# Pacing the weight-piece DMA stream on the sync queue with waits on the landing of earlier pieces

A Trainium2 kernel in raw Bass, reviewed for correctness before it was run.

## The reference

~~~python
import numpy as np
import jax
import jax.numpy as jnp
def _softmax(x, axis=-1):
    return jax.nn.softmax(x, axis=axis)
def _gelu(x):
    return jax.nn.gelu(x, approximate=True)
def _silu(x):
    return jax.nn.silu(x)
def _sigmoid(x):
    return jax.nn.sigmoid(x)
def _layernorm(x, axis=-1, eps=1e-05):
    m = jnp.mean(x, axis=axis, keepdims=True)
    v = jnp.var(x, axis=axis, keepdims=True)
    return (x - m) / jnp.sqrt(v + eps)
def _scatter_add(tgt, idx, src, axis=0):
    return tgt.at[idx].add(src)
def _segment_sum(src, seg, n):
    return jax.ops.segment_sum(src, seg, n)
kernel_name = 'mk_gnn_preln_d2_gnn_r32_db7d26'
def setup_inputs(seed: int=0):
    np.random.seed(seed)
    _w = jnp.asarray
    def _rec_inputs():
        import jax
        import jax.numpy as jnp
        _gk = jax.random.key(seed)
        x = -0.0005963 + 1.001 * jax.random.normal(jax.random.fold_in(_gk, 1), (96, 1024), jnp.float32)
        _s = jax.random.randint(jax.random.fold_in(_gk, 2), (768,), 0, 96, jnp.int32)
        _d = jax.random.randint(jax.random.fold_in(_gk, 3), (768,), 0, 96, jnp.int32)
        _loop = jnp.arange(96, dtype=jnp.int32)
        src = jnp.concatenate([_s, _d, _loop])
        dst = jnp.concatenate([_d, _s, _loop])
        _o = jnp.argsort(dst, stable=True)
        src = src[_o]
        dst = dst[_o]
        edge_type_5 = jax.random.randint(jax.random.fold_in(_gk, 12), (1632,), 0, 5, jnp.int32)
        edge_type_8 = jax.random.randint(jax.random.fold_in(_gk, 13), (1632,), 0, 8, jnp.int32)
        return (x, src, dst, edge_type_5, edge_type_8)
    x, src, dst, edge_type_5, edge_type_8 = _rec_inputs()
    def _L0_gnn_setup():
        import jax, jax.numpy as jnp
        import numpy as np
        N = 96
        E = 3072
        IN_F = 1024
        OUT_F = 1024
        H = 16
        D = OUT_F // H
        NUM_ETYPES = 4
        def _build_mask(edge_index, edge_type, edge_type_weights, dtype):
            src, dst = (edge_index[0], edge_index[1])
            w = jax.nn.softplus(edge_type_weights)
            mask = jnp.full((N, N), -jnp.inf, dtype=dtype)
            mask = mask.at[src, dst].set(w[edge_type - 1])
            diag = jnp.diagonal(mask)
            idx = jnp.arange(N)
            mask = mask.at[idx, idx].set(jnp.where(jnp.isneginf(diag), w[3], diag))
            return mask
        key = jax.random.key(seed)
        ks = jax.random.split(key, 20)
        p = lambda k, shape: jax.random.normal(k, shape, dtype=jnp.float32) * 0.02
        return {'x': jax.random.normal(ks[0], (N, IN_F), dtype=jnp.float32), 'edge_index': jax.random.randint(ks[1], (2, E), 0, N), 'edge_type': jax.random.randint(ks[2], (E,), 1, NUM_ETYPES + 1), 'edge_type_weights': jnp.ones((NUM_ETYPES,), jnp.float32) + 0.1 * jax.random.normal(ks[3], (NUM_ETYPES,), dtype=jnp.float32), 'wq': p(ks[4], (OUT_F, IN_F)), 'bq': p(ks[5], (OUT_F,)), 'wk': p(ks[6], (OUT_F, IN_F)), 'bk': p(ks[7], (OUT_F,)), 'wv': p(ks[8], (OUT_F, IN_F)), 'bv': p(ks[9], (OUT_F,)), 'wiq': p(ks[10], (OUT_F, OUT_F)), 'biq': p(ks[11], (OUT_F,)), 'wik': p(ks[12], (OUT_F, OUT_F)), 'bik': p(ks[13], (OUT_F,)), 'wiv': p(ks[14], (OUT_F, OUT_F)), 'biv': p(ks[15], (OUT_F,)), 'wo': p(ks[16], (OUT_F, OUT_F)), 'bo': p(ks[17], (OUT_F,))}
    _L0_gnn_all = _L0_gnn_setup()
    _L0_gnn_in = {k: v for k, v in _L0_gnn_all.items() if k in ('edge_type_weights', 'wq', 'bq', 'wk', 'bk', 'wv', 'bv', 'wiq', 'biq', 'wik', 'bik', 'wiv', 'biv', 'wo', 'bo')}
    del _L0_gnn_all
    def _L1_gnn_setup():
        import jax, jax.numpy as jnp
        import numpy as np
        N, D, R, E = (10000, 1024, 8, 2500)
        def _rgcn(x, edge_index, edge_type, weight, root, bias):
            src, dst = (edge_index[0], edge_index[1])
            msgs = x[src]
            out = x @ root + bias
            n = x.shape[0]
            for r in range(weight.shape[0]):
                mask = (edge_type == r).astype(x.dtype)
                sums = jax.ops.segment_sum(msgs * mask[:, None], dst, num_segments=n)
                cnt = jax.ops.segment_sum(mask, dst, num_segments=n)
                mean = sums / jnp.maximum(cnt, 1.0)[:, None]
                out = out + mean @ weight[r]
            return out
        key = jax.random.key(seed)
        ks = jax.random.split(key, 8)
        s = 1.0 / np.sqrt(D)
        x = jax.random.normal(ks[0], (N, D), dtype=jnp.float32)
        edge_index = jax.random.randint(ks[1], (2, E), 0, N, dtype=jnp.int64)
        edge_type = jax.random.randint(ks[2], (E,), 0, R, dtype=jnp.int64)
        weight = jax.random.normal(ks[3], (R, D, D), dtype=jnp.float32) * s
        root = jax.random.normal(ks[4], (D, D), dtype=jnp.float32) * s
        bias = jnp.zeros((D,), dtype=jnp.float32)
        w_gate = jax.random.normal(ks[5], (2 * D, D), dtype=jnp.float32) * (1.0 / np.sqrt(2 * D))
        b_gate = jnp.zeros((D,), dtype=jnp.float32)
        return {'x': x, 'edge_index': edge_index, 'edge_type': edge_type, 'weight': weight, 'root': root, 'bias': bias, 'w_gate': w_gate, 'b_gate': b_gate}
    _L1_gnn_all = _L1_gnn_setup()
    _L1_gnn_in = {k: v for k, v in _L1_gnn_all.items() if k in ('weight', 'root', 'bias', 'w_gate', 'b_gate')}
    del _L1_gnn_all
    return {'x': x, 'src': src, 'dst': dst, 'edge_type_5': edge_type_5, 'edge_type_8': edge_type_8, 'L0_gnn_edge_type_weights': _L0_gnn_in['edge_type_weights'], 'L0_gnn_wq': _L0_gnn_in['wq'], 'L0_gnn_bq': _L0_gnn_in['bq'], 'L0_gnn_wk': _L0_gnn_in['wk'], 'L0_gnn_bk': _L0_gnn_in['bk'], 'L0_gnn_wv': _L0_gnn_in['wv'], 'L0_gnn_bv': _L0_gnn_in['bv'], 'L0_gnn_wiq': _L0_gnn_in['wiq'], 'L0_gnn_biq': _L0_gnn_in['biq'], 'L0_gnn_wik': _L0_gnn_in['wik'], 'L0_gnn_bik': _L0_gnn_in['bik'], 'L0_gnn_wiv': _L0_gnn_in['wiv'], 'L0_gnn_biv': _L0_gnn_in['biv'], 'L0_gnn_wo': _L0_gnn_in['wo'], 'L0_gnn_bo': _L0_gnn_in['bo'], 'L1_gnn_weight': _L1_gnn_in['weight'], 'L1_gnn_root': _L1_gnn_in['root'], 'L1_gnn_bias': _L1_gnn_in['bias'], 'L1_gnn_w_gate': _L1_gnn_in['w_gate'], 'L1_gnn_b_gate': _L1_gnn_in['b_gate']}
def reference(x, src, dst, edge_type_5, edge_type_8, L0_gnn_edge_type_weights, L0_gnn_wq, L0_gnn_bq, L0_gnn_wk, L0_gnn_bk, L0_gnn_wv, L0_gnn_bv, L0_gnn_wiq, L0_gnn_biq, L0_gnn_wik, L0_gnn_bik, L0_gnn_wiv, L0_gnn_biv, L0_gnn_wo, L0_gnn_bo, L1_gnn_weight, L1_gnn_root, L1_gnn_bias, L1_gnn_w_gate, L1_gnn_b_gate):
    import jax
    import jax.numpy as jnp
    def _L0_gnn_ref(x, edge_index, edge_type, edge_type_weights, wq, bq, wk, bk, wv, bv, wiq, biq, wik, bik, wiv, biv, wo, bo):
        import jax, jax.numpy as jnp
        import numpy as np
        N = 96
        E = 3072
        IN_F = 1024
        OUT_F = 1024
        H = 16
        D = OUT_F // H
        NUM_ETYPES = 4
        def _build_mask(edge_index, edge_type, edge_type_weights, dtype):
            src, dst = (edge_index[0], edge_index[1])
            w = jax.nn.softplus(edge_type_weights)
            mask = jnp.full((N, N), -jnp.inf, dtype=dtype)
            mask = mask.at[src, dst].set(w[edge_type - 1])
            diag = jnp.diagonal(mask)
            idx = jnp.arange(N)
            mask = mask.at[idx, idx].set(jnp.where(jnp.isneginf(diag), w[3], diag))
            return mask
        q = x @ wq.T + bq
        k = x @ wk.T + bk
        v = x @ wv.T + bv
        q2 = (q @ wiq.T + biq).reshape(N, H, D).transpose(1, 0, 2)
        k2 = (k @ wik.T + bik).reshape(N, H, D).transpose(1, 0, 2)
        v2 = (v @ wiv.T + biv).reshape(N, H, D).transpose(1, 0, 2)
        mask = _build_mask(edge_index, edge_type, edge_type_weights, x.dtype)
        scale = 1.0 / np.sqrt(D).astype(np.float32)
        scores = jnp.einsum('hnd,hmd->hnm', q2, k2) * scale + mask[None]
        attn = jax.nn.softmax(scores, axis=-1)
        out = jnp.einsum('hnm,hmd->hnd', attn, v2)
        out = out.transpose(1, 0, 2).reshape(N, OUT_F)
        return out @ wo.T + bo
    def _L1_gnn_ref(x, edge_index, edge_type, weight, root, bias, w_gate, b_gate):
        import jax, jax.numpy as jnp
        import numpy as np
        N, D, R, E = (10000, 1024, 8, 2500)
        def _rgcn(x, edge_index, edge_type, weight, root, bias):
            src, dst = (edge_index[0], edge_index[1])
            msgs = x[src]
            out = x @ root + bias
            n = x.shape[0]
            for r in range(weight.shape[0]):
                mask = (edge_type == r).astype(x.dtype)
                sums = jax.ops.segment_sum(msgs * mask[:, None], dst, num_segments=n)
                cnt = jax.ops.segment_sum(mask, dst, num_segments=n)
                mean = sums / jnp.maximum(cnt, 1.0)[:, None]
                out = out + mean @ weight[r]
            return out
        u = _rgcn(x, edge_index, edge_type, weight, root, bias)
        z = jnp.concatenate([u, x], axis=1) @ w_gate + b_gate
        h = jnp.tanh(u) * z + x * (1.0 - z)
        return h
    edge_index = jnp.stack([src, dst])
    h = jnp.maximum(_layernorm(x, axis=-1), 0.0)
    x = x + _L0_gnn_ref(h, edge_index, edge_type_5, L0_gnn_edge_type_weights, L0_gnn_wq, L0_gnn_bq, L0_gnn_wk, L0_gnn_bk, L0_gnn_wv, L0_gnn_bv, L0_gnn_wiq, L0_gnn_biq, L0_gnn_wik, L0_gnn_bik, L0_gnn_wiv, L0_gnn_biv, L0_gnn_wo, L0_gnn_bo)
    h = jnp.maximum(_layernorm(x, axis=-1), 0.0)
    x = x + _L1_gnn_ref(h, edge_index, edge_type_8, L1_gnn_weight, L1_gnn_root, L1_gnn_bias, L1_gnn_w_gate, L1_gnn_b_gate)
    return x
_drawn_inputs = setup_inputs
def setup_inputs(seed=0):
    import zlib
    import numpy as np
    out = dict(_drawn_inputs(seed))
    spreads = {'L1_gnn_bias': (0.0, 0.1), 'L1_gnn_b_gate': (0.0, 0.1)}
    factors = {'L0_gnn_edge_type_weights': 60.599,
     'L0_gnn_wq': 8.0,
     'L0_gnn_bq': 8.0,
     'L0_gnn_wk': 8.0,
     'L0_gnn_bk': 64.0,
     'L0_gnn_bv': 5.727,
     'L0_gnn_wiq': 8.0,
     'L0_gnn_biq': 42.425,
     'L0_gnn_wik': 8.0,
     'L0_gnn_bik': 64.0,
     'L0_gnn_biv': 3.573}
    for name, (base, spread) in spreads.items():
        noise = np.random.default_rng([zlib.crc32(name.encode()), seed]).standard_normal(out[name].shape)
        drawn = base * np.exp(spread * noise) if base else spread * noise
        out[name] = jnp.asarray(drawn.astype(out[name].dtype))
    for name, factor in factors.items():
        out[name] = (out[name] * factor).astype(out[name].dtype)
    return out
~~~

## The kernel before

This version passed the check below.

Parts that the change does not touch are left out, as marked.

~~~python
from contextlib import ExitStack
import numpy as np
import concourse.bass as bass
from concourse import mybir
F32 = mybir.dt.float32
F32R = mybir.dt.float32r
F16 = mybir.dt.float16
I32 = mybir.dt.int32
ALU = mybir.AluOpType
ACT = mybir.ActivationFunctionType
AX = mybir.AxisListType
P = 128
LN_EPS = 1e-5
NO_EDGE = -1e30
WQ, WK, WIQ, WIK, WV, WIV, WO, ROOT, REL0 = range(9)
RELATIONS = 8
WG_X, WG_U = REL0 + RELATIONS, REL0 + RELATIONS + 1
PIECES = 4
SEQUENCE = [WQ, WK, WIQ, WIK, WV, WIV, WO, ROOT, WG_X, *range(REL0, REL0 + RELATIONS), WG_U]
KINDS = [0, 2, 1, 3]
KINDS_WIV = [0, 1, 2, 3]
SLOTS = 10
PACK = 2048
def kind_of(n):
    return (KINDS_WIV if SEQUENCE[n // PIECES] == WIV else KINDS)[n % PIECES]
def transfers(n):
    if n == 0:
        return [slice(0, P)]
    return [slice(j, P, 4) for j in range(4)]
def landed(n):
    return 16 * sum(len(transfers(i)) for i in range(n % SLOTS, n + 1, SLOTS))
B_Q, B_K, B_IQ, B_IK, B_V, B_IV, B_O, B_U, B_Z = range(9)
TAKEN = [WQ, WK, WIQ, WIK, WV, WIV, WO, REL0 + RELATIONS - 1]
def gnn_kernel(nc, x, weights, biases, edge_columns, edge_rows, type_weights, out):
    N, D = x.shape
    C = D // P
    HALF = D // 2
    CH = C // 2
    R = RELATIONS
    HEADS = 16
    HD = D // HEADS
    HH = HEADS // 2
    HQ = HH // 2
    EP = edge_columns.shape[0]
    EC = edge_columns.shape[1] // 4
    E = EP * EC
    BANK_CHUNKS = EC // 4
    SCALE = float(HD) ** -0.5
    N_PIECES = PIECES * len(SEQUENCE)
    TW = N * CH
    NB = biases.shape[0]
    assert D == 1024 and N % 32 == 0 and N <= P and EC == 16 and EP <= P
    assert weights.shape[0] == N_PIECES
    assert E < PACK and R == 8
    with ExitStack() as ctx:
        def sb(name, shape, dt=F32):
            return ctx.enter_context(nc.sbuf_tensor(name, shape, dt))
        def sem(name):
            return ctx.enter_context(nc.semaphore(name))
        raw = sb("raw", [P, SLOTS, CH * HALF])
        x_sb = sb("x_sb", [N, D])
        rows = sb("rows", [N, D])
        v2 = sb("v2", [P, D])
        out_rows = sb("out_rows", [N, D])
        hT = sb("hT", [P, C * N])
        qT = sb("qT", [P, C * N])
        kT = sb("kT", [P, C * N])
        q2T = sb("q2T", [P, C * N])
        k2T = sb("k2T", [P, C * N])
        xT = sb("xT", [P, C * N])
        uT = sb("uT", [P, C * N])
        gateT = sb("gateT", [P, C * N])
        baseT = sb("baseT", [P, C * N])
        outT = sb("outT", [P, C * N])
        mean = sb("mean", [P, C, R * N])
        centredT, squareT, h2T = qT, q2T, kT
        chunk_sum = k2T[:, 0:4 * N].rearrange("p (t n) -> p t n", n=N)
        x1_diag, x1_scale = k2T[0:N, 4 * N:5 * N], k2T[:, 5 * N:6 * N]
        inv_width = sb("inv_width", [P, HD])
        rT = uT
        scale_diag, scale_all = k2T[0:N, 0:N], k2T[:, N:2 * N]
        attn = sb("attn", [N, HEADS * N])
        attnT = sb("attnT", [N, HEADS * N])
        msgs = [sb(f"msgs_{s}", [N, D], F32R) for s in ("high", "low")]
        counts = sb("counts", [N, R * N], F32R)
        per_count = sb("per_count", [P, R * N])
        packed = sb("packed", [N, TW], I32)
        packed_low = sb("packed_low", [N, TW], I32)
        packed_high = sb("packed_high", [N, TW], I32)
        bias_rows = sb("bias_rows", [NB * C, P])
        bias_cols = sb("bias_cols", [P, NB * C])
        ident = sb("ident", [P, P])
        ones = sb("ones", [P, P], F32R)
        pow_args = sb("pow_args", [N, 2])
        stats = sb("stats", [N, 2, 6])
        ones_f = sb("ones_f", [N, P])
        moments = sb("moments", [N, 4])
        row_max = sb("row_max", [N, HEADS])
        row_sum = sb("row_sum", [N, HEADS])
        row_inv = sb("row_inv", [N, HEADS])
        edge_i = sb("edge_i", [EP, 4 * EC], I32)
        edge_f = sb("edge_f", [EP, 4 * EC])
        edge_tmp = sb("edge_tmp", [EP, 8 * EC])
        KEY_ROWS = 3 * 32 + 2
        key_mul = sb("key_mul", [KEY_ROWS, EP], F16)
        node_iota = sb("node_iota", [EP, TW], F16)
        src_hot = sb("src_hot", [EP, EC, N], F16)
        dst_hot = sb("dst_hot", [EP, EC, N], F16)
        base_i = sb("base_i", [EP, EC], I32)
        tw_in = sb("tw_in", [N, 4])
        tw = sb("tw", [N, 16])
        mask = sb("mask", [N, N])
        mask_t = sb("mask_t", [N, 4, N])
        code_i = sb("code_i", [N, N], I32)
        code_f = sb("code_f", [N, N])
        code_m = sb("code_m", [N, 2, N])
        row_i = mean[0:KEY_ROWS, :, :].rearrange("p c n -> p (c n)").bitcast(I32)[:, 0:E // 4]
        row_h = gateT[0:KEY_ROWS, :].bitcast(F16)[:, 0:E // 4]
        iota_i = per_count[0:EP, 0:TW].bitcast(I32)
        same_key = v2[0:EP, :].bitcast(F16)[:, 0:EC * EP].rearrange("p (c e) -> p c e", e=EP)
        rel_hot = mean[0:EP, :, :].rearrange("p c n -> p (c n)").bitcast(F16)[:, 0:EC * TW]\
            .rearrange("p (e n) -> p e n", n=TW)
        acc = [ctx.enter_context(nc.psum_tensor(f"acc{i}", [P, 2, HALF], F32)) for i in range(2)]
        turn = ctx.enter_context(nc.psum_tensor("turn", [P, 2, HALF], F32))
        side = ctx.enter_context(nc.psum_tensor("side", [P, 2, HALF], F32))
        x_landed = [sem(f"x_landed{b}") for b in range(2)]
        bias_landed = sem("bias_landed")
        rows_landed = sem("rows_landed")
        edges_landed = sem("edges_landed")
        types_landed = sem("types_landed")
        raw_landed = [sem(f"raw_landed{s}") for s in range(SLOTS)]
        out_landed = sem("out_landed")
        piece_used = sem("piece_used")
        consts_ready = sem("consts_ready")
        vec = sem("vec")
        pool = sem("pool")
        x_turned = sem("x_turned")
        x_biased = sem("x_biased")
        bias_turned = sem("bias_turned")
        bias_ready = sem("bias_ready")
        moments_ready = sem("moments_ready")
        scale_ready = sem("scale_ready")
        diag_ready = sem("diag_ready")
        scale_shown = sem("scale_shown")
        scale_taken = sem("scale_taken")
        h_scaled = sem("h_scaled")
        normed = sem("normed")
        h_turned = sem("h_turned")
        h_ready = sem("h_ready")
        taken = sem("taken")
        edges_ready = sem("edges_ready")
        row_ready = sem("row_ready")
        rows_cleared = sem("rows_cleared")
        iota_made = sem("iota_made")
        iota_ready = sem("iota_ready")
        keys_shown = sem("keys_shown")
        keys_compared = sem("keys_compared")
        same_masked = sem("same_masked")
        dup_found = sem("dup_found")
        code_ready = sem("code_ready")
        src_hot_ready = sem("src_hot_ready")
        dst_equal = sem("dst_equal")
        dst_hot_ready = sem("dst_hot_ready")
        rel_hot_ready = sem("rel_hot_ready")
        codes_shown = sem("codes_shown")
        codes_taken = sem("codes_taken")
        code_decoded = sem("code_decoded")
        type_w_ready = sem("type_w_ready")
        soft = sem("soft")
        mask_ready = sem("mask_ready")
        counted = sem("counted")
        counts_split = sem("counts_split")
        counts_taken = sem("counts_taken")
        totals_shown = sem("totals_shown")
        totals_taken = sem("totals_taken")
        per_count_ready = sem("per_count_ready")
        scores_shown = sem("scores_shown")
        scores_taken = sem("scores_taken")
        max_ready = sem("max_ready")
        shifted = sem("shifted")
        exp_ready = sem("exp_ready")
        inv_ready = sem("inv_ready")
        probs_ready = sem("probs_ready")
        attn_turned = sem("attn_turned")
        v2_turned = sem("v2_turned")
        v2_ready = sem("v2_ready")
        mixed = sem("mixed")
        mix_ready = sem("mix_ready")
        rows_turned = sem("rows_turned")
        chunks_summed = sem("chunks_summed")
        mean_shown = sem("mean_shown")
        centred = sem("centred")
        r_ready = sem("r_ready")
        squared = sem("squared")
        squares_summed = sem("squares_summed")
        var_shown = sem("var_shown")
        var_ready = sem("var_ready")
        x1_diag_ready = sem("x1_diag_ready")
        x1_scale_shown = sem("x1_scale_shown")
        h2_ready = sem("h2_ready")
        root_taken = sem("root_taken")
        msgs_high = sem("msgs_high")
        msgs_low = sem("msgs_low")
        sums_shown = sem("sums_shown")
        mean_ready = sem("mean_ready")
        sums_taken = sem("sums_taken")
        mean_later = sem("mean_later")
        tanh_ready = sem("tanh_ready")
        gate_ready = sem("gate_ready")
        z_taken = sem("z_taken")
        z_shown = sem("z_shown")
        out_made = sem("out_made")
        out_turned = sem("out_turned")
        out_ready = sem("out_ready")
        out_first = sem("out_first")
        out_last = sem("out_last")
        def edges(k):
            return edge_f[:, k * EC:(k + 1) * EC]
        src_f, dst_f, type5_f, type8_f = (edges(k) for k in range(4))
        tmp = [edge_tmp[:, k * EC:(k + 1) * EC] for k in range(8)]
        key_f, rel_key_f, code_e, base_f, dup_f, zero_f, rel_step_f, upper_f = tmp
        def first_piece(m):
            return PIECES * SEQUENCE.index(m)
        def done_at(m, b):
            return first_piece(m) + (2 + 2 * b if m == WIV else 3 + b)
        def taken_at(m, b):
            return 2 * TAKEN.index(m) + b + 1
        def bank(t, b):
            return t[:, b, 0:TW]
        def half(t, b):
            return t[:, b * TW:(b + 1) * TW]
        def cols(t, b):
            return t[:, b * HALF:(b + 1) * HALF]
        def fourth(t, q):
            return t[:, q * D // 4:(q + 1) * D // 4]
        def h_turn(q):
            return (turn, acc[1])[q // 2][:, q % 2, 0:2 * N]
        def by_chunk(ap):
            return ap.rearrange("p (c n) -> p c n", n=N)
        def bias_of(m, b):
            at = m * C + b * CH
            return bias_cols[:, at:at + CH].rearrange("p (c a) -> p c a", a=1).to_broadcast([P, CH, N])
        block = ctx.enter_context(nc.Block())
        @block.sync
        def _(sp):
            def fetch(n):
                where = PIECES * SEQUENCE[n // PIECES] + kind_of(n)
                if n >= SLOTS:
                    sp.wait_ge(piece_used, n - SLOTS + 1)
                for part in transfers(n):
                    sp.dma_start(raw[part, n % SLOTS, :], weights[where, part]).then_inc(raw_landed[n % SLOTS], 16)
            sp.dma_start(cols(x_sb, 0), cols(x, 0)).then_inc(x_landed[0], 16)
            for n in range(N_PIECES):
                fetch(n)
            sp.wait_ge(out_first, 2)
            sp.dma_start(cols(out, 0), cols(out_rows, 0)).then_inc(out_landed, 16)
            sp.wait_ge(out_last, 1)
            sp.dma_start(out[:, D - P:D], out_rows[:, D - P:D]).then_inc(out_landed, 16)
            sp.wait_ge(out_landed, 48)
        @block.gpsimd
        def _(gp):
            own = [0]
            def step(ins):
                own[0] += 1
                ins.then_inc(pool, 1)
                gp.wait_ge(pool, own[0])
            gp.memset(row_i, 0).then_inc(rows_cleared, 1)
            step(gp.memset(ident[:, :], 0.0))
            gp.affine_select(out=ident[:, :], in_=ident[:, :], compare_op=ALU.not_equal, fill=1.0, base=0,
                             pattern=[[-1, P]], channel_multiplier=1).then_inc(consts_ready, 1)
            gp.memset(ones[:, :].bitcast(F32), 1.0).then_inc(consts_ready, 1)
            gp.memset(ones_f[:, :], 1.0).then_inc(consts_ready, 1)
            gp.memset(inv_width[:, :], 1.0 / D).then_inc(consts_ready, 1)
            gp.memset(pow_args[:, 0:1], LN_EPS).then_inc(consts_ready, 1)
            gp.memset(pow_args[:, 1:2], -0.5).then_inc(consts_ready, 1)
            gp.iota(iota_i, [[1, TW]], base=0, channel_multiplier=0).then_inc(iota_made, 1)
            gp.wait_ge(consts_ready, 6)
            def inverse_root():
                gp.tensor_tensor(moments[:, 3:4], moments[:, 2:3], pow_args[:, 1:2],
                                 ALU.pow).then_inc(scale_ready, 1)
            gp.wait_ge(moments_ready, 1)
            step(gp.tensor_tensor(moments[:, 2:3], moments[:, 1:2], pow_args[:, 0:1], ALU.add))
            inverse_root()
            step(gp.memset(key_mul[:, :], 1.0))
            for q in range(1, 4):
                step(gp.memset(key_mul[32 * q:32 * q + 1, :], float(N)))
            gp.memset(key_mul[0:1, :], float(N)).then_inc(edges_ready, 1)
            gp.wait_ge(edges_landed, 16)
            step(gp.tensor_copy(edge_f[:, :], edge_i[:, :]))
            step(gp.tensor_scalar(zero_f, src_f, float(N), None, ALU.mult))
            gp.tensor_tensor(key_f, zero_f, dst_f, ALU.add).then_inc(edges_ready, 1)
            step(gp.tensor_scalar(upper_f, type8_f, float(R // 2), float(R // 2), ALU.is_ge, ALU.mult))
            gp.tensor_scalar(rel_step_f, upper_f, (PACK - 1) / (R // 2), 1.0, ALU.mult, ALU.add).then_inc(edges_ready, 1)
            step(gp.tensor_tensor(dup_f, type8_f, upper_f, ALU.subtract))
            step(gp.tensor_scalar(dup_f, dup_f, float(N), None, ALU.mult))
            gp.tensor_tensor(rel_key_f, dup_f, dst_f, ALU.add).then_inc(edges_ready, 1)
            step(gp.tensor_scalar(zero_f, type5_f, 0.0, 4.0, ALU.is_equal, ALU.mult))
            step(gp.tensor_tensor(code_e, type5_f, zero_f, ALU.add))
            step(gp.iota(base_i[:, :], [[8, EC]], base=8, channel_multiplier=0))
            step(gp.tensor_copy(base_f, base_i[:, :]))
            step(gp.tensor_tensor(code_e, code_e, base_f, ALU.add))
            gp.wait_ge(keys_compared, 4)
            gp.affine_select(out=same_key[:, :, :], in_=same_key[:, :, :], compare_op=ALU.is_gt, fill=0.0,
                             base=0, pattern=[[0, EC], [1, EP]], channel_multiplier=-1).then_inc(same_masked, 1)
            gp.wait_ge(dup_found, 1)
            step(gp.tensor_scalar(zero_f, dup_f, 0.0, None, ALU.is_equal))
            gp.tensor_tensor(code_e, code_e, zero_f, ALU.mult).then_inc(code_ready, 1)
            gp.wait_ge(code_decoded, 1)
            gp.wait_ge(type_w_ready, 1)
            step(gp.tensor_scalar(code_m[:, 0, :], code_f[:, :], 0.0, 4.0, ALU.is_equal, ALU.mult))
            step(gp.tensor_tensor(code_m[:, 1, :], code_m[:, 0, :], ident[0:N, 0:N], ALU.mult))
            step(gp.tensor_tensor(code_m[:, 0, :], code_f[:, :], code_m[:, 1, :], ALU.add))
            gp.tensor_scalar(mask[:, :], code_m[:, 0, :], 0.0, NO_EDGE, ALU.is_equal, ALU.mult).then_inc(pool, 1)
            for k in range(4):
                gp.tensor_scalar(mask_t[:, k, :], code_m[:, 0, :], float(k + 1), tw[:, 12 + k:13 + k],
                                 ALU.is_equal, ALU.mult).then_inc(pool, 1)
            own[0] += 5
            gp.wait_ge(pool, own[0])
            for k in range(3):
                step(gp.tensor_tensor(mask[:, :], mask[:, :], mask_t[:, k, :], ALU.add))
            gp.tensor_tensor(mask[:, :], mask[:, :], mask_t[:, 3, :], ALU.add).then_inc(mask_ready, 1)
            gp.wait_ge(var_ready, 1)
            inverse_root()
            gp.wait_ge(per_count_ready, 4)
            for c in range(C):
                gp.wait_ge(sums_taken, c + 1)
                gp.tensor_tensor(mean[:, c, TW:2 * TW], mean[:, c, TW:2 * TW], half(per_count, 1),
                                 ALU.mult).then_inc(mean_later, 1)
        @block.scalar
        def _(act):
            act.dma_start(cols(x_sb, 1), cols(x, 1)).then_inc(x_landed[1], 16)
            act.dma_start(bias_rows[:, :], biases.rearrange("m (c p) -> (m c) p", p=P)).then_inc(bias_landed, 16)
            act.wait_ge(rows_cleared, 1)
            for k in range(2):
                act.dma_start(row_i[k:KEY_ROWS:32, :],
                              edge_rows[k:k + 1, :].rearrange("a (q e) -> (a q) e", q=4)).then_inc(rows_landed, 16)
            act.dma_start(edge_i[:, :], edge_columns).then_inc(edges_landed, 16)
            act.dma_start(tw_in[:, :], type_weights.to_broadcast([N, 4])).then_inc(types_landed, 16)
            for q in range(4):
                act.wait_ge(h_turned, q + 1)
                act.activation(rT[:, 2 * q * N:2 * (q + 1) * N], h_turn(q), ACT.Copy).then_inc(h_ready, 1)
            act.wait_ge(bias_turned, 1)
            act.activation(bias_cols[:, :], side[:, 1, TW:TW + NB * C], ACT.Copy).then_inc(bias_ready, 1)
            act.wait_ge(rows_landed, 32)
            act.activation(row_h, row_i, ACT.Copy).then_inc(row_ready, 1)
            act.wait_ge(iota_made, 1)
            act.activation(node_iota[:, :], iota_i, ACT.Copy).then_inc(iota_ready, 1)
            act.wait_ge(types_landed, 16)
            act.activation(tw[:, 0:4], tw_in[:, :], ACT.Abs).then_inc(soft, 1)
            act.activation(tw[:, 8:12], tw_in[:, :], ACT.Relu).then_inc(soft, 1)
            act.wait_ge(soft, 2)
            act.activation(tw[:, 4:8], tw[:, 0:4], ACT.Exp, scale=-1.0).then_inc(soft, 1)
            act.wait_ge(soft, 3)
            act.activation(tw[:, 0:4], tw[:, 4:8], ACT.Ln, bias=1.0).then_inc(soft, 1)
            def exponentials(h):
                act.wait_ge(shifted, h + 1)
                span = attn[:, h * HH * N:(h + 1) * HH * N]
                act.activation(span, span, ACT.Exp).then_inc(exp_ready, 1)
            def take_v2(b):
                act.wait_ge(v2_turned, b + 1)
                act.activation(cols(v2, b)[0:N, :], acc[0][0:N, b, :], ACT.Copy).then_inc(v2_ready, 1)
            def take_mix(b):
                act.wait_ge(mixed, b + 1)
                act.activation(half(hT, b), bank(turn, b), ACT.Copy).then_inc(mix_ready, 1)
            exponentials(0)
            exponentials(1)
            take_v2(0)
            take_mix(0)
            take_v2(1)
            take_mix(1)
            for b in range(2):
                act.wait_ge(centred, b + 1)
                act.activation(half(hT, b), half(centredT, b), ACT.Relu).then_inc(r_ready, 1)
            for b in range(2):
                act.activation(half(squareT, b), half(centredT, b), ACT.Square).then_inc(squared, 1)
            act.wait_ge(counts_split, 1)
            act.activation(half(counts, 0), packed_low[:, :], ACT.Copy).then_inc(counts_taken, 1)
            act.wait_ge(counts_split, 2)
            act.activation(half(counts, 1), packed_high[:, :], ACT.Copy, scale=1.0 / PACK).then_inc(counts_taken, 1)
            act.wait_ge(totals_shown, 1)
            act.activation(per_count[:, :].rearrange("p (b n) -> p b n", b=2), side[:, :, 0:TW],
                           ACT.Copy).then_inc(totals_taken, 1)
            act.wait_ge(rows_turned, (P // 32) * (N // 32))
            for b in range(2):
                act.activation(cols(msgs[0], b), cols(rows, b), ACT.Copy).then_inc(msgs_high, 1)
            for c in range(C):
                act.wait_ge(sums_shown, 2 * c + 2)
                act.activation(mean[:, c, TW:2 * TW], bank((turn, side)[c % 2], 1), ACT.Copy).then_inc(sums_taken, 1)
            for b in range(2):
                act.wait_ge(taken, taken_at(TAKEN[-1], b))
                act.activation(half(gateT, b), half(uT, b), ACT.Tanh).then_inc(tanh_ready, 1)
            act.wait_ge(out_turned, 1)
            act.activation(fourth(out_rows, 0), turn[0:N, 0, 0:D // 4], ACT.Copy).then_inc(out_first, 1)
            act.wait_ge(out_turned, 2)
            act.activation(out_rows[:, HALF:D - P], turn[0:N, 1, 0:3 * P], ACT.Copy).then_inc(out_ready, 1)
            act.wait_ge(out_ready, 1)
            act.dma_start(out[:, HALF:D - P], out_rows[:, HALF:D - P]).then_inc(out_landed, 16)
            act.wait_ge(out_landed, 48)
        @block.vector
        def _(dve):
            own = [0]
            def step(ins):
                own[0] += 1
                ins.then_inc(vec, 1)
                dve.wait_ge(vec, own[0])
            def take(m, b, dst, bias):
                dve.wait_ge(piece_used, done_at(m, b))
                a = acc[1 if SEQUENCE.index(m) % 2 or m >= ROOT else 0]
                dve.tensor_tensor(by_chunk(half(dst, b)), by_chunk(bank(a, b)), bias_of(bias, b),
                                  ALU.add).then_inc(taken, 1)
            def take_both(m, dst, bias):
                for b in range(2):
                    take(m, b, dst, bias)
            def aggregate():
                own[0] += 2
                dve.wait_ge(vec, own[0])
                return dve.bn_aggr(moments[:, 0:2], stats[:, :, :])
            for b in range(2):
                dve.wait_ge(x_landed[b], 16)
                dve.bn_stats(stats[:, b, :], cols(x_sb, b)).then_inc(vec, 1)
            aggregate().then_inc(moments_ready, 1)
            dve.wait_ge(moments_ready, 1)
            for q in range(4):
                dve.tensor_scalar(fourth(rows, q), fourth(x_sb, q), moments[:, 0:1], 0.0,
                                  ALU.subtract, ALU.max).then_inc(normed, 1)
            dve.wait_ge(scale_ready, 1)
            dve.tensor_scalar(scale_diag[:, :], ident[0:N, 0:N], moments[:, 3:4], None,
                              ALU.mult).then_inc(diag_ready, 1)
            dve.wait_ge(bias_ready, 1)
            for b in range(2):
                dve.wait_ge(x_turned, b + 1)
                dve.tensor_tensor(by_chunk(half(xT, b)), by_chunk(bank(side, b)), bias_of(B_O, b),
                                  ALU.add).then_inc(x_biased, 1)
            def compare_keys(r):
                dve.wait_ge(keys_shown, r + 1)
                if r == 0:
                    dve.wait_ge(edges_ready, 2)
                shown = (turn, side)[r]
                for b in range(2):
                    c = (2 * r + b) * BANK_CHUNKS
                    key = key_f[:, c:c + BANK_CHUNKS].rearrange("p (c a) -> p c a", a=1)
                    dve.tensor_tensor(same_key[:, c:c + BANK_CHUNKS, :],
                                      shown[0:EP, b, 0:BANK_CHUNKS * EP].rearrange("p (c e) -> p c e", e=EP),
                                      key.to_broadcast([EP, BANK_CHUNKS, EP]),
                                      ALU.is_equal).then_inc(keys_compared, 1)
            def one_hot(dst, node, done):
                dve.tensor_tensor(dst[:, :, :],
                                  node_iota[:, 0:N].rearrange("p (a n) -> p a n", a=1).to_broadcast([EP, EC, N]),
                                  node.rearrange("p (c a) -> p c a", a=1).to_broadcast([EP, EC, N]),
                                  ALU.is_equal).then_inc(done, 1)
# ... lines 451 to 537 left out
            for i in range(N // 32):
                for j in range(N // 32):
                    dve.transpose(squares(attnT, j, i), squares(attn, i, j)).then_inc(attn_turned, 1)
                    if i == 1 and j == 0:
                        take(WIV, 0, kT, B_IV)
            take(WIV, 1, kT, B_IV)
# ... lines 544 to 651 left out
        def _(pe):
            def piece(n, moving, a, opens=True, closes=True):
                s, kind = n % SLOTS, kind_of(n)
                b, k0 = kind // 2, CH * (kind % 2)
                pe.wait_ge(raw_landed[s], landed(n))
                for c in range(CH):
                    for k in range(CH):
                        for g in range(2):
                            at = k * HALF + c * P + g * HD
                            mm = pe.matmul(a[g * HD:(g + 1) * HD, b, c * N:(c + 1) * N], raw[:, s, at:at + HD],
                                           moving(k0 + k), start=opens and k0 == 0 and c == 0 and k == 0,
                                           stop=closes and k0 > 0 and c == CH - 1 and k == CH - 1)
                mm.then_inc(piece_used, 1)
            def of(t):
# ... lines 666 to 799 left out
            piece(n + 3, of(hT), acc[0])
            def average(to, part, first, last):
                for g in range(2):
                    mm = pe.matmul(to[g * HD:(g + 1) * HD, :], inv_width[:, :], chunk_sum[:, part, :], start=first,
                                   stop=last)
                return mm
# ... lines 806 to 813 left out
            def sum_messages(c):
# ... lines 815 to 819 left out
                for s in range(2):
                    for b in range(2):
                        if c >= 2 and s == 0:
                            pe.wait_ge((mean_ready, sums_taken)[b], c - 1)
                        mm = pe.matmul(bank((turn, side)[c % 2], b), msgs[s][:, c * P:(c + 1) * P], half(counts, b),
# ... lines 825 to 852 left out
            for r in range(R):
                n = first_piece(REL0 + r)
                for j in range(PIECES):
                    if r == 0 and j < 2:
                        pe.wait_ge(root_taken, j + 1)
                    if r == 0 and j % 2 == 0:
                        pe.wait_ge(mean_ready, CH if j == 0 else C)
                    if r == R // 2 and j % 2 == 0:
                        pe.wait_ge(mean_later, CH if j == 0 else C)
                    piece(n + j, of_mean(r), acc[1], opens=r == 0, closes=r == R - 1)
            def gate_piece(n):
                s, kind = n % SLOTS, kind_of(n)
                b, k0 = kind // 2, CH * (kind % 2)
                pe.wait_ge(raw_landed[s], landed(n))
                for c in range(CH):
                    alone = b == 1 and c >= 2
                    z = side[:, c - 2, 0:N] if alone else acc[0][:, b, c * N:(c + 1) * N]
                    for k in range(CH):
                        for g in range(2):
                            at = k * HALF + c * P + g * HD
                            mm = pe.matmul(z[g * HD:(g + 1) * HD, :], raw[:, s, at:at + HD], of(uT)(k0 + k),
                                           start=k0 == 0 and k == 0 and (c == 0 or alone),
                                           stop=k0 > 0 and k == CH - 1 and (alone or c == (CH - 1, 1)[b]))
                    if b == 1 and k0 > 0 and c > 0:
                        mm.then_inc(z_shown, 1)
                if not (b == 1 and k0 > 0):
                    mm.then_inc(piece_used, 1)
            n = first_piece(WG_U)
# ... lines 881 to 897 left out
def kernel(**inputs):
# ... lines 899 to 902 left out
    D = gate.shape[1]
# ... lines 904 to 909 left out
    E = a["src"].shape[0]
# ... lines 911 to 923 left out
    args = [nc.dram_tensor(k, v.shape, mybir.dt.from_np(v.dtype), kind="ExternalInput").ap()
            for k, v in arrays.items()]
    out = nc.dram_tensor("out", a["x"].shape, F32, kind="ExternalOutput").ap()
# ... lines 927 to 930 left out
~~~

## The change

The sync engine streams 72 weight pieces into ten rotating slots of `raw`, each piece after the first as four transfers of 32 interleaved partitions. The change limits how far that stream runs ahead. The first transfer of a piece waits until the piece two before it has landed, and each later transfer waits until one more quarter of the preceding piece has landed. About one piece's worth of transfers then stays in flight, so pieces arrive in order and the tensor engine gets the next one sooner.

~~~diff
--- before.py
+++ after.py
@@ -246,9 +246,13 @@
             def fetch(n):
                 where = PIECES * SEQUENCE[n // PIECES] + kind_of(n)
                 if n >= SLOTS:
                     sp.wait_ge(piece_used, n - SLOTS + 1)
-                for part in transfers(n):
+                for j, part in enumerate(transfers(n)):
+                    if n >= 3 and j == 0:
+                        sp.wait_ge(raw_landed[(n - 2) % SLOTS], landed(n - 2))
+                    elif n >= 3:
+                        sp.wait_ge(raw_landed[(n - 1) % SLOTS], landed(n - 1) - 16 * (4 - j))
                     sp.dma_start(raw[part, n % SLOTS, :], weights[where, part]).then_inc(raw_landed[n % SLOTS], 16)
             sp.dma_start(cols(x_sb, 0), cols(x, 0)).then_inc(x_landed[0], 16)
             for n in range(N_PIECES):
                 fetch(n)
~~~

## The check

The check is the build for the chip, then a run in the instruction-level simulator with its race detector on. The run must end, and the outputs must be finite and agree with the reference within bounds. The ways it can end:

A. it passes
B. a data race: two accesses to the same memory (SBUF, PSUM or DRAM) that nothing orders, a PSUM bank conflict among them
C. a semaphore race: a wait that different increments can meet, or an increment or clear that is not ordered with a wait and can change what the wait sees
D. deadlock or hang: instructions wait on each other for ever, whether the build finds the cycle, the simulator stops, or the run times out
E. NaN or inf turns up in an output or on the way
F. wrong values: finite, but they differ from the reference by more than the check allows
G. a read of memory that was never written or still holds another tile's data, or an access out of bounds
H. the build refuses the kernel: no space, an operand or instruction that the hardware rules do not allow, or a check of the builder such as low-precision accumulation
I. the chip stops the program with an error

## The review, before the run

**Scope.** Only `fetch` on the sync engine changes. Destinations, sources, increments and the tensor engine's waits stay as they were. The change adds waits on `raw_landed`, which previously only the tensor engine waited on.

**Counts.** `transfers(0)` has one part and every other piece has four.
- `landed(1)` = 64, `landed(2)` = 64, `landed(10)` = 16 + 64 = 80, `landed(12)` = 128.
- The guard `n >= 3` keeps n-1 >= 2, so the literal 4 in `16 * (4 - j)` always matches four transfers.
- For n = 3 the waits are `raw_landed[1] >= 64`, then `raw_landed[2] >= 16, 32, 48`.
- For n = 11 the later waits are on `raw_landed[0]`, at 32, 48 and 64. The 16 from piece 0 is included correctly.

**Deadlock.** Every new wait names a DMA issued earlier on the same engine, and DMAs do not wait for anything once issued. `piece_used` for n-10 needs only older pieces. No cycle appears, and every threshold can be reached.

**Slot reuse.** `sp.wait_ge(piece_used, n - SLOTS + 1)` still precedes each overwrite. The tensor engine still waits for the full count with `pe.wait_ge(raw_landed[s], landed(n))` before reading. No read depends on a new wait, so neither a data race nor a value change follows from the edit.

**Full-count waits.** `landed(n - 2)` is the total of everything issued so far on that slot's semaphore. The next increments on it come from piece n+8, later in the sync program. Only one set of increments can meet this wait, so it is safe.

**Partial-count waits (least trust).** The doubtful line is `sp.wait_ge(raw_landed[(n - 1) % SLOTS], landed(n - 1) - 16 * (4 - j))`.
- At n = 3, j = 1, piece 2 has been issued as four DMAs with no wait between them. All four add 16 to `raw_landed[2]`, and the wait asks for 16 of a possible 64.
- Nothing orders those four completions. The Trainium skill "DMA: Bandwidth & Descriptors" says completion is not FIFO per issuing engine. It also says that when DMAs in flight share a semaphore, a threshold meant for one can be filled by engine increments of another.
- The 16 may therefore come from transfer 0, from transfer 3, or from a mixture. The thresholds 32 and 48 are ambiguous in the same way.
- In steady state the pacing does not repair this. Transfer j+1 of piece n-1 waits on a count of piece n-2, not on transfer j of its own piece. Two or more transfers of piece n-1 can still be in flight together, and all four have been issued before `fetch(n)` begins.

Elsewhere in the code shown, a semaphore shared by several DMAs is waited on only at its complete total: `rows_landed` at 32, `out_landed` at 48, and the tensor engine's `landed(n)`. `x_landed` is split in two so that each half can be awaited alone. The new line is the first to wait inside a group of concurrent DMA increments.

For throttling alone, it would not matter which quarter landed. A race detector that checks whether a wait has a unique set of increments behind it does not know that the wait guards nothing. It should object at the first such wait, in `fetch(3)`. The change escapes only if the detector treats DMAs of one queue as completing in order.

**Other checks.** Shapes, dtypes, PSUM use and numerics are untouched. The final output stores only start after the stream has been issued, as before.

Chances: A 27%, B 2%, C 67%, D 2%, E 0%, F 1%, G 0%, H 1%, I 0%.

Forecast: C.

## The result

The version failed with a semaphore race.

~~~text
SemaphoreRace: SP (I-65) waits for semaphore $108 raw_landed2 >= 16, which can be met by SP (I-58) (incremented it to 16) and also by SP (I-61) (incremented it to 64): on hardware the wait may pass after either.
~~~

## The repair

A later version passed the same check. Against the failing version:

~~~diff
--- before.py
+++ after.py
@@ -241,23 +241,21 @@
             at = m * C + b * CH
             return bias_cols[:, at:at + CH].rearrange("p (c a) -> p c a", a=1).to_broadcast([P, CH, N])
         block = ctx.enter_context(nc.Block())
         @block.sync
         def _(sp):
             def fetch(n):
                 where = PIECES * SEQUENCE[n // PIECES] + kind_of(n)
                 if n >= SLOTS:
                     sp.wait_ge(piece_used, n - SLOTS + 1)
-                for j, part in enumerate(transfers(n)):
-                    if n >= 3 and j == 0:
-                        sp.wait_ge(raw_landed[(n - 2) % SLOTS], landed(n - 2))
-                    elif n >= 3:
-                        sp.wait_ge(raw_landed[(n - 1) % SLOTS], landed(n - 1) - 16 * (4 - j))
+                if n >= 3:
+                    sp.wait_ge(raw_landed[(n - 2) % SLOTS], landed(n - 2))
+                for part in transfers(n):
                     sp.dma_start(raw[part, n % SLOTS, :], weights[where, part]).then_inc(raw_landed[n % SLOTS], 16)
             sp.dma_start(cols(x_sb, 0), cols(x, 0)).then_inc(x_landed[0], 16)
             for n in range(N_PIECES):
                 fetch(n)
             sp.wait_ge(out_first, 2)
             sp.dma_start(cols(out, 0), cols(out_rows, 0)).then_inc(out_landed, 16)
             sp.wait_ge(out_last, 1)
             sp.dma_start(out[:, D - P:D], out_rows[:, D - P:D]).then_inc(out_landed, 16)
             sp.wait_ge(out_landed, 48)
~~~

## Why

**The fault.** The line at fault is the partial-count wait on a semaphore that four transfers share: `sp.wait_ge(raw_landed[(n - 1) % SLOTS], landed(n - 1) - 16 * (4 - j))`.

**Which trip the message names.** The message gives `raw_landed2 >= 16`.
- Slot 2 is awaited by this line when (n - 1) % 10 is 2, so at n = 3, 13, 23 and so on.
- At n = 3, `landed(2)` is 64, and j = 1 gives 64 - 48 = 16.
- At n = 13, `landed(12)` is 128, so the thresholds are 80, 96 and 112, and later trips go higher.
- The reported wait is therefore `fetch(3)` at j = 1, the first trip on which the line runs.

**The order of events.** `fetch(2)` has no landing wait, because `n >= 3` is false. It issues four DMAs in a row, each with `.then_inc(raw_landed[n % SLOTS], 16)` on slot 2.
- The tool says I-58 brought the semaphore to 16 and I-61 brought it to 64, so they were the first and the last of those four increments in its run.
- Nothing orders the four completions against each other. The wait asks for 16 of 64, so either transfer could be the one that meets it.
- That is what the message reports. The thresholds 32 and 48 at j = 2 and j = 3 have the same form, but the message does not mention them.
- Later pieces keep the form. Transfer 0 of piece n waits on the total of piece n - 2 and transfers 1 to 3 on counts of piece n - 1, never on an earlier transfer of their own piece.

**The repair.** The decisive edit is the removal of the `elif n >= 3:` branch with its partial wait. No remaining `raw_landed` wait in `fetch` asks for less than everything issued so far on its slot.

The kept wait, `sp.wait_ge(raw_landed[(n - 2) % SLOTS], landed(n - 2))`, was already in the failing version at j = 0. In the repair it only moves out of the loop. It has one meaning: all increments issued on that slot must have arrived, because the next ones come from piece n + 8, later in the same program. The repaired version passes with it, so that wait was never the problem. The return from `enumerate` to a plain loop is a consequence of the removal.

**Cure or silence.** The repair removes the ambiguous condition itself and does not merely hide it. It also loosens the pacing. In the failing version, for n >= 3 and leaving piece 0 aside, after transfer j of piece n was issued, at most about five transfers' worth was outstanding: 4 - j of piece n - 1, and j + 1 of piece n. The repaired version can have all of pieces n - 1 and n in flight, which is eight transfers.

**Not settled.**
- No timing is shown for either version.
- Whether the later partial waits would have been reported is not shown.
- Keeping quarter-level pacing with a separate semaphore for each quarter of each slot should also give each wait a single source. That is not run.

## On a chip

The ambiguity is real on a chip: by the Trainium skill's "DMA: Bandwidth & Descriptors", an intermediate semaphore value does not tell which bytes have landed, and increments of several DMAs in flight can fill one threshold together. No wrong data follows from the code shown, because the partial wait only paces issue. Each piece read in the code shown still waits for the full `landed(n)`, and each slot overwrite waits on `piece_used`, so the harm would be limited to transfers issued at other moments than the line suggests.

## The review in hindsight

The forecast was C and the result is C, on the wait and trip that the review named: `fetch(3)`, j = 1, a wait for 16 of 64 on `raw_landed[2]`.

The deciding step was to put numbers into `landed(n - 1) - 16 * (4 - j)` and ask which DMA could supply the 16. The review saw that piece 2 issues four transfers with no wait between them. It then checked whether steady-state pacing repaired this, and found that transfers are paced against the preceding piece and not against each other.

Separating the full-count wait from the partial one was also right, since the repair keeps the first and drops the second.

The review further saw that no data depends on the partial wait, and did not let that argue the race away.

## What to carry to other kernels

When a change adds a wait on a semaphore that several DMAs in flight increment, compare the threshold with the total issued on it so far. Where nothing orders their completions, a threshold below that total can be met by different transfers; here it was reported as a semaphore race, although the wait only throttles issue and guards no data. Wait for the complete total, and check that no further increment on that semaphore can be issued before the wait is met. The Trainium skill's DMA page advises one semaphore for each in-flight slot; this kernel had that, but four transfers shared each one, and where nothing orders their completions, a wait for a single transfer needs a semaphore which the other transfers in flight do not increment.
